# Three graph convolutions and an edge-filtered message product with layer norms

A Trainium2 kernel in raw Bass, and a series of changes to it. Each change is traced through the code, then its result is given.

The kernel runs as a sequence of blocks in which every engine has its own instruction stream and semaphores order the streams. In the layer block, each of three passes makes ITS = 135 iterations of U = 12 steps: the pool gathers rows of `h_d` into `msg`, the vector engine builds one-hot rows in `hot`, the tensor engine multiplies the two into one of six PSUM slots, and the vector engine adds the result to `agg`. The scalar engine copies gather indices into `idx` and, between steps, the engines compute an edge filter with Exp and Ln. A later block takes NB = 391 blocks of 512 edges through two-slot buffers: rows of `x1_d` are gathered into `hgat`, multiplied by the filter, transposed, and scanned into running products. The last block gathers the products at `last_row`, applies the final linear map and a shifted softplus, and normalizes.

## The inputs

The reference program's inputs, by name, type and shape:

~~~text
x: float32 [6250, 128]
src: int32 [200000]
dst: int32 [200000]
edge_attr_128: float32 [200000, 128]
edge_weight: float32 [200000]
L0_gnn_W1: float32 [128, 128]
L0_gnn_b1: float32 [128]
L0_gnn_W2: float32 [128, 128]
L0_gnn_b2: float32 [128]
L0_gnn_W3: float32 [128, 128]
L0_gnn_b3: float32 [128]
L1_gnn_W1: float32 [128, 128]
L1_gnn_b1: float32 [128]
L1_gnn_W2: float32 [128, 128]
L1_gnn_b2: float32 [128]
L1_gnn_W3: float32 [128, 128]
L1_gnn_b3: float32 [128]
~~~

## The kernel

This version passes the check below. Parts that the changes do not touch are left out, as marked.

~~~python
import math
import numpy as np
import concourse.bass as bass
from concourse import mybir
from contextlib import ExitStack
F32 = mybir.dt.float32
BF16 = mybir.dt.bfloat16
I32 = mybir.dt.int32
ALU = mybir.AluOpType
ACT = mybir.ActivationFunctionType
P = 128
N = 6250
E = 200000
D = 128
NT = -(-N // P)
NP = NT * P
NW = NT + 1
CH = -(-E // P)
C4 = 4
BLK = P * C4
NB = -(-E // BLK)
EP = NB * BLK
U = 12
H = U // 2
ITS = -(-(CH + NT) // U)
STEPS = ITS * U
ST = -(-STEPS // P)
FULL = E // BLK
TAIL = E - FULL * BLK
PADNODE = 8191
RT = NT + 1
HG = 17
HB = EP // P // HG
CUTOFF = 5.0
LN2 = 0.6931471805599453
SOFT_MAX = 18.0
EPS = 1e-5
DELTA = CUTOFF / (D - 1)
COEFF = -0.5 / (DELTA * DELTA)
def gnn(nc, x, src, dst, edge_attr, edge_weight, w1, b1, w2, b2, w3, b3, v1, c1, v2, c2, v3, c3, out):
    scratch = lambda name, shape, dt: nc.dram_tensor(name, shape, dt, kind="Internal").ap()
    src_d = scratch("src_padded", (EP,), I32)
    dst_d = scratch("dst_padded", (EP,), I32)
    prev_d = scratch("dst_of_previous_edge", (EP,), I32)
    wt_d = scratch("weight_padded", (EP,), F32)
    win_d = scratch("step_windows", (ST * P,), I32)
    row_d = scratch("row_starts", (RT * P,), F32)
    h_d = scratch("h_rows", (NP, D), F32)
    x1_d = scratch("x1_rows", (NP, D), F32)
    g_d = scratch("edge_filter", (EP, D), F32)
    run_d = scratch("running_products", (EP + 1, D), F32)
    ONES_ROW = EP
# ... lines 53 to 55 left out
    with outer:
        sb_in = lambda stack: (lambda name, shape, dt=F32: stack.enter_context(nc.sbuf_tensor(name, shape, dt)))
        sb = sb_in(outer)
        sem = lambda name: outer.enter_context(nc.semaphore(name))
# ... lines 60 to 72 left out
        banks = [outer.enter_context(nc.psum_tensor(f"bank{i}", [P, 512], F32)) for i in range(8)]
        with ExitStack() as ph:
# ... lines 75 to 82 left out
            with nc.Block() as block:
                @block.gpsimd
                def _(pool):
                    nc.gpsimd.memset(pad_i[:], PADNODE)
                    nc.gpsimd.memset(lead_i[:], -1)
                    nc.gpsimd.memset(ones_row[:], 1.0)
                    nc.gpsimd.memset(pad_w[:], 0.0).then_inc(s_pads, 1)
                    nc.gpsimd.iota(iota_i[:], [[1, P]], base=0, channel_multiplier=0)
                    nc.gpsimd.iota(pcol_i[:], [[1, 1]], base=0, channel_multiplier=1).then_inc(s_iota, 1)
                @block.vector
                def _(dve):
                    dve.wait_ge(s_iota, 1)
                    nc.vector.tensor_copy(iota_f[:], iota_i[:])
                    nc.vector.tensor_copy(pcol[:], pcol_i[:]).then_inc(s_const, 1)
                    dve.wait_ge(s_const, 1)
                    nc.vector.tensor_scalar(ident[:], iota_f[:], pcol[:, 0:1], None, ALU.is_equal)
                @block.sync
                def _(sp):
                    sp.dma_start(src_d[0:E].rearrange("(a b) -> a b", a=16),
                                 src.rearrange("(a b) -> a b", a=16)).then_inc(s_copied, 16)
                    for ap in (dst_d[0:E], prev_d[1:E + 1]):
                        sp.dma_start(ap.rearrange("(a b) -> a b", a=16),
                                     dst.rearrange("(a b) -> a b", a=16)).then_inc(s_copied, 16)
                    sp.dma_start(wt_d[0:E].rearrange("(a b) -> a b", a=16),
                                 edge_weight.rearrange("(a b) -> a b", a=16)).then_inc(s_copied, 16)
                    sp.wait_ge(s_pads, 1)
                    row = lambda ap: ap.rearrange("(a b) -> a b", a=1)
                    sp.dma_start(row(src_d[E:EP]), pad_i[:, 0:EP - E]).then_inc(s_copied, 16)
                    sp.dma_start(row(dst_d[E:EP]), pad_i[:, 0:EP - E]).then_inc(s_copied, 16)
                    sp.dma_start(row(prev_d[E + 1:EP]), pad_i[:, 0:EP - E - 1]).then_inc(s_copied, 16)
                    sp.dma_start(row(prev_d[0:1]), lead_i[:]).then_inc(s_copied, 16)
                    sp.dma_start(row(wt_d[E:EP]), pad_w[:, 0:EP - E]).then_inc(s_copied, 16)
                    sp.dma_start(run_d[ONES_ROW:ONES_ROW + 1, :], ones_row[:]).then_inc(s_copied, 16)
                    sp.wait_ge(s_copied, 10 * 16)
        with ExitStack() as ph:
            sbt = sb_in(ph)
            CR = EP // P
# ... lines 120 to 152 left out
            with nc.Block() as block:
                @block.sync
                def _(sp):
                    with nc.allow_non_contiguous_dma(reason="first dst of every chunk"):
                        sp.dma_start(first_i[:], dst_rows[:, 0:1].rearrange("c o -> o c")).then_inc(s_first, 16)
                    sp.wait_ge(s_win, 1)
                    with nc.allow_non_contiguous_dma(reason="small table"):
                        sp.dma_start(win_d.rearrange("(t p) -> p t", p=P), win_i[:]).then_inc(s_wind, 16)
                    sp.wait_ge(s_wind, 16)
                    sp.dma_start(windows[:], win_d.rearrange("(a b) -> a b", a=1)).then_inc(s_winl, 16)
                    sp.wait_ge(s_rs, 1)
                    with nc.allow_non_contiguous_dma(reason="small table"):
                        sp.dma_start(row_d.rearrange("(t p) -> p t", p=P), start_f[:]).then_inc(s_rsd, 16)
                    sp.wait_ge(s_rsd, 16)
                    rows = row_d.rearrange("(a b) -> a b", a=1)
                    sp.dma_start(norm_dst[:, :], rows[:, 1:NP + 1].to_broadcast([P, NP])).then_inc(s_rb, 16)
                    with nc.allow_non_contiguous_dma(reason="small table"):
                        sp.dma_start(end_f[:], row_d[1:NP + 1].rearrange("(t p) -> p t", p=P)).then_inc(s_rb, 16)
                    sp.wait_ge(s_winl, 16)
                    sp.wait_ge(s_rb, 32)
                @block.gpsimd
                def _(pool):
                    nc.gpsimd.iota(chunk_no[:], [[1, CR]], base=0, channel_multiplier=0)
                    nc.gpsimd.iota(number_i[:], [[P, RT]], base=0, channel_multiplier=1).then_inc(s_num, 1)
                    pool.wait_ge(s_start, 1)
                    nc.gpsimd.partition_broadcast(start_b[:], start_r[:])
                    nc.gpsimd.partition_broadcast(first_b[:], first_r[:]).then_inc(s_bc, 1)
                    pool.wait_ge(s_chunk, 1)
                    for t in range(ST):
                        for rows, table in ((srows, src_rows), (drows, dst_rows)):
                            pool.indirect_dma_start(out=rows[:, t, :], out_offset=None, in_=table,
                                                    in_offset=bass.IndirectOffsetOnAxis(ap=chunk_i[:, t:t + 1], axis=0)
                                                    ).then_inc(s_srows, 16)
                    pool.wait_ge(s_rowc, 1)
                    for t in range(RT):
                        if t >= 2:
                            pool.wait_ge(s_rowused, t - 1)
                        pool.indirect_dma_start(out=nrows[:, t % 2, :], out_offset=None, in_=dst_rows,
                                                in_offset=bass.IndirectOffsetOnAxis(ap=rowc_i[:, t:t + 1], axis=0)
                                                ).then_inc(s_nrows[t % 2], 16)
                @block.vector
                def _(dve):
# ... lines 195 to 203 left out
                    nc.vector.tensor_copy(number[:], number_i[:])
                    nc.vector.tensor_tensor(start_r[:], first_w[:], chunk_no[:], ALU.add).then_inc(s_start, 1)
                    dve.wait_ge(s_bc, 1)
                    dve.wait_ge(s_start, 1)
# ... lines 208 to 226 left out
                    for g in range(2 * ST):
                        t, dstside = g // 2, g % 2
                        dve.wait_ge(s_tp, g + 1)
                        table = steps_dst if dstside else steps_src
                        nc.vector.tensor_copy(table[:, t * P:(t + 1) * P], banks[g % 8][:, 0:P]).then_inc(s_tpc, 1)
                    dve.wait_ge(s_tpc, 2 * ST)
                    nc.vector.tensor_copy(steps_src[:, STEPS:STEPS + H], steps_src[:, 0:H])
# ... lines 234 to 239 left out
                    nc.vector.scalar_tensor_tensor(start_f[:], rowc_f[:], float(P), inrow[:], ALU.mult,
                                                   ALU.add).then_inc(s_rs, 1)
                    dve.wait_ge(s_rs, 1)
                    dve.wait_ge(s_rb, 32)
# ... lines 244 to 264 left out
                def _(act):
                    act.wait_ge(s_deg, 1)
                    nc.scalar.activation(norm_dst[:], norm_dst[:], ACT.Sqrt)
                @block.tensor
                def _(pe):
                    pe.wait_ge(s_rel, 1)
                    for g in range(2 * ST):
                        rows = drows if g % 2 else srows
                        if g >= 8:
                            pe.wait_ge(s_tpc, g - 7)
                        nc.tensor.transpose(banks[g % 8][:, 0:P], rows[:, g // 2, :].bitcast(F32),
                                            ident[:]).then_inc(s_tp, 1)
        with ExitStack() as ph:
            sbt = sb_in(ph)
            TB = -(-NB // P)
# ... lines 280 to 289 left out
            with nc.Block() as block:
                @block.sync
                def _(sp):
                    views = ((b_src, src_d), (b_dst, dst_d), (b_prev, prev_d),
                             (b_wt, wt_d))
                    for t in range(TB):
                        r = rows_of(t)
                        for tile, flat in views:
                            sp.dma_start(tile[0:r, t, :], flat[t * P * BLK:(t * P + r) * BLK].rearrange(
                                "(b e) -> b e", e=BLK)).then_inc(s_b, 16)
                    sp.wait_ge(s_b, 4 * TB * 16)
# ... lines 301 to 334 left out
                def _(act):
                    act.wait_ge(s_ang, 1)
                    for t in range(TB):
                        r = rows_of(t)
                        nc.scalar.activation(b_ang[0:r, t, :], b_ang[0:r, t, :], ACT.Sin, bias=half_pi[0:r, :],
                                             scale=-math.pi / CUTOFF).then_inc(s_sin, 1)
                @block.tensor
                def _(pe):
                    pe.wait_ge(s_rdy, 1)
                    for g in range(3 * TB):
                        t, r = g // 3, rows_of(g // 3)
                        if g >= 8:
                            pe.wait_ge(s_t2c, g - 7)
                        tile = (b_src[:].bitcast(F32), b_dst[:].bitcast(F32), b_ang[:])[g % 3]
                        for c in range(C4):
                            last = nc.tensor.transpose(banks[g % 8][:, c * P:c * P + r],
                                                       tile[0:r, t, :].rearrange("b (e c) -> b c e", c=C4)[:, c, :],
                                                       ident[0:r, 0:r])
                        last.then_inc(s_t2, 1)
        with ExitStack() as ph:
            sbt = sb_in(ph)
            CR = EP // P
            part_i = sbt("part_i", [P, CR], I32)
            low = sbt("low", [P, CR], BF16)
            high = sbt("high", [P, CR], BF16)
            iota_b = sbt("iota_b", [P, P], BF16)
            zero_b = sbt("zero_b", [P, P], BF16)
            hot_low = sbt("hot_low", [P, 2, HG, P], BF16)
            hot_high = sbt("hot_high", [P, 2, HG, NT], BF16)
            counts = banks[0][:, 0:NT]
            s_l3, s_parts, s_low, s_hist, s_sqrt = (sem(n) for n in
                ("s_l3", "s_parts", "s_hot_bins", "s_hist", "s_sqrt"))
            srcs = edge_src[:].rearrange("p b c -> p (b c)")
            with nc.Block() as block:
                @block.vector
                def _(dve):
                    links = [0]
                    def link(ins):
                        links[0] += 1
                        ins.then_inc(s_l3, 1)
                        dve.wait_ge(s_l3, links[0])
                    link(nc.vector.tensor_scalar(part_i[:], srcs, P - 1, None, ALU.bitwise_and))
                    link(nc.vector.tensor_copy(low[:], part_i[:]))
                    link(nc.vector.tensor_scalar(part_i[:], srcs, 7, None, ALU.arith_shift_right))
                    nc.vector.tensor_copy(iota_b[:], iota_f[:])
                    nc.vector.memset(zero_b[:], 0.0)
                    link(nc.vector.tensor_copy(high[:], part_i[:]))
                    nc.vector.tensor_scalar(srcs, srcs, float(N - 1), None, ALU.min).then_inc(s_parts, 1)
                    with dve.Fori(0, HB // 2) as i:
                        for j in range(2):
# ... lines 385 to 395 left out
                def _(pe):
                    pe.wait_ge(s_parts, 1)
                    nc.tensor.matmul(counts, zero_b[:], zero_b[:, 0:NT], start=True, stop=False).then_inc(s_hist, 2)
                    with pe.Fori(0, HB // 2) as i:
                        for j in range(2):
                            pe.wait_ge(s_low, i * 2 + (j + 1))
                            for g in range(HG):
                                last = nc.tensor.matmul(counts, hot_low[:, j, g, :], hot_high[:, j, g, :],
                                                        start=False, stop=False)
                            last.then_inc(s_hist, 1)
                    nc.tensor.matmul(counts, zero_b[:], zero_b[:, 0:NT], start=False, stop=True).then_inc(s_hist, 1)
                @block.scalar
                def _(act):
                    act.wait_ge(s_sqrt, 1)
                    nc.scalar.activation(norm_src[:], norm_src[:], ACT.Sqrt)
        x_sb = sb("x_sb", [P, NT, D])
        with ExitStack() as ph:
# ... lines 413 to 418 left out
            idx = sbt("idx", [P, U], I32)
            msg = sbt("msg", [P, U, D])
            hot = sbt("hot", [P, U, P])
            v1_sb, v2_sb = sbt("v1_sb", [D, D]), sbt("v2_sb", [D, D])
# ... lines 423 to 425 left out
            ones_r = sbt("ones_r", [1, P])
            center = sbt("center", [P, 1])
            halves = sbt("halves", [P, 1])
            dist = sbt("dist", [P, BLK])
            sq = sbt("sq", [P, BLK])
            basis = sbt("basis", [P, BLK])
            t1, e1, s1 = sbt("t1", [P, BLK]), sbt("e1", [P, BLK]), sbt("s1", [P, BLK])
            t2, e2 = sbt("t2", [P, BLK]), sbt("e2", [P, BLK])
            y2 = sbt("y2", [P, C4, D])
            ef = sbt("ef", [P, C4, D])
            g_out = sbt("g_out", [P, C4, D])
            ps1, ps2 = banks[2], banks[3]
            slots = banks[0:2] + banks[4:8]
            s_x, s_w, s_cst, s_xt, s_xtc = (sem(n) for n in ("s_x", "s_w", "s_cst", "s_xt", "s_xtc"))
            s_hp, s_hc, s_hst = sem("s_h_in_psum"), sem("s_h_copied"), sem("s_h_stored")
            s_zero, s_scaled, s_relu = sem("s_agg_zeroed"), sem("s_agg_scaled"), sem("s_x_ready")
            s_idx, s_half = sem("s_idx_ready"), sem("s_half_begun")
            s_gat = [sem(f"s_gathered{u}") for u in range(U)]
            s_hot, s_mm, s_acc = sem("s_hot_ready"), sem("s_summed"), sem("s_accumulated")
            s_dist, s_sqr, s_bas, s_z1, s_t1, s_e1, s_l1, s_s1 = (sem(n) for n in (
                "s_dist_in", "s_squared", "s_basis", "s_z1", "s_t1", "s_e1", "s_l1", "s_s1"))
            s_z2, s_t2_, s_e2, s_l2_, s_y2, s_ef, s_g, s_gst = (sem(n) for n in (
                "s_z2", "s_t2_", "s_e2", "s_l2_", "s_y2", "s_ef_in", "s_g_ready", "s_g_stored"))
            s_ft, s_ln, s_bn, s_rv, s_sd, s_x1, s_x1d = (sem(n) for n in (
                "s_back", "s_resid", "s_moments", "s_recip", "s_rstd", "s_x1", "s_x1d"))
            mom = sbt("mom", [P, NT, 2])
            stat = sbt("stat", [P, NT, 6])
            rstd = sbt("rstd", [P, NT])
            HGRP = 4
            groups = [(a, min(a + HGRP, NT)) for a in range(0, NT, HGRP)]
            NG = len(groups)
            filters = [ITS, ITS, FULL - 2 * ITS]
            XCH = 7
            XW = NP // XCH
# ... lines 460 to 464 left out
            with nc.Block() as block:
# ... lines 466 to 490 left out
                    sp.dma_start(dist[:], wt_row[:, FULL * BLK:EP].to_broadcast([P, BLK])).then_inc(s_dist, 16)
                    sp.wait_ge(s_g, FULL)
                    sp.dma_start(g_rows[:, FULL - 1], g_out[:]).then_inc(s_gst, 16)
                    sp.wait_ge(s_g, FULL + 1)
                    sp.dma_start(ef[0:TAIL // C4], edge_attr[FULL * BLK:E, :].rearrange("(p c) d -> p c d", c=C4)
                                 ).then_inc(s_ef, 16)
                    sp.wait_ge(s_g, FULL + 2)
                    sp.dma_start(g_rows[:, FULL], g_out[:]).then_inc(s_gst, 16)
                    sp.wait_ge(s_gst, 16 * (FULL + 2))
                @block.gpsimd
                def _(pool):
                    for k in range(3):
                        pool.wait_ge(s_hst, 16 * XCH * (k + 1))
                        with pool.Fori(0, ITS) as it:
                            for u in range(U):
                                if u % H == 0:
                                    pool.wait_ge(s_idx, it * 2 + (2 * ITS * k + u // H + 1))
                                    pool.sem_inc(s_half, 1)
                                pool.indirect_dma_start(
                                    out=msg[:, u, :], out_offset=None, in_=h_d,
                                    in_offset=bass.IndirectOffsetOnAxis(ap=idx[:, u:u + 1], axis=0)
                                ).then_inc(s_gat[u], 16)
                @block.scalar
                def _(act):
                    def copy_idx(step, half, done):
                        act.wait_ge(s_mm, done)
                        nc.scalar.copy(idx[:, half * H:(half + 1) * H],
                                       steps_src[:, bass.ds(step, H)]).then_inc(s_idx, 1)
                    def basis_of(b):
                        act.wait_ge(s_dist, b * 16 + 16)
                        nc.scalar.activation(sq[:], dist[:], ACT.Square, bias=center[:]).then_inc(s_sqr, 1)
                        act.wait_ge(s_sqr, b + 1)
                        nc.scalar.activation(basis[:], sq[:], ACT.Exp, scale=COEFF).then_inc(s_bas, 1)
                    def soft(b, t, e, s_in, s_exp, s_out):
                        act.wait_ge(s_in, b + 1)
                        nc.scalar.activation(e[:], t[:], ACT.Exp).then_inc(s_exp, 1)
                        act.wait_ge(s_exp, b + 1)
                        nc.scalar.activation(t[:], e[:], ACT.Ln, bias=halves[:], scale=0.5).then_inc(s_out, 1)
                    act.wait_ge(s_cst, 1)
                    act.wait_ge(s_mm, U)
                    nc.scalar.copy(idx[:, 0:H], steps_src[:, 0:H]).then_inc(s_idx, 1)
                    for k in range(3):
                        for j in range(XCH):
                            a, b = j * NT // XCH, (j + 1) * NT // XCH
                            act.wait_ge(s_hc, NG * k + -(-b // HGRP))
                            act.dma_start(h_rows[:, a:b, :], hs[:, a:b, :]).then_inc(s_hst, 16)
                        if k == 2:
                            act.wait_ge(s_hst, 16 * XCH * 3)
                            act.dma_start(x_sb[:, 0:NT - 1, :], x[0:(NT - 1) * P, :].rearrange(
                                "(t p) d -> p t d", p=P)).then_inc(s_x, 16)
                            act.dma_start(x_sb[0:N - (NT - 1) * P, NT - 1, :], x[(NT - 1) * P:N, :]).then_inc(s_x, 16)
                        def iteration(it, filtered):
                            copy_idx(it * U + H, 1, it * U + (STEPS * k + U))
                            if filtered:
                                b = it + ITS * k
                                basis_of(b)
                                soft(b, t1, e1, s_t1, s_e1, s_l1)
                            copy_idx(it * U + U, 0, it * U + (STEPS * k + U + H))
                            if filtered:
                                soft(b, t2, e2, s_t2_, s_e2, s_l2_)
                        with act.Fori(0, filters[k]) as it:
                            iteration(it, True)
                        if filters[k] < ITS:
                            with act.Fori(filters[k], ITS) as it:
                                iteration(it, False)
                        for j in range(XCH):
                            act.wait_ge(s_scaled, XCH * k + j + 1)
                            nc.scalar.activation(xT[:, j * XW:(j + 1) * XW], agg[:, j * XW:(j + 1) * XW],
                                                 ACT.Relu if k < 2 else ACT.Identity, bias=bs[k][:]
                                                 ).then_inc(s_relu, 1)
                    basis_of(FULL)
                    soft(FULL, t1, e1, s_t1, s_e1, s_l1)
                    soft(FULL, t2, e2, s_t2_, s_e2, s_l2_)
                    act.wait_ge(s_rv, 1)
                    nc.scalar.activation(rstd[:], rstd[:], ACT.Sqrt).then_inc(s_sd, 1)
                    for j in range(XCH):
                        act.wait_ge(s_x1, j + 1)
                        act.dma_start(x1_rows[:, 7 * j:7 * j + 7, :], x_sb[:, 7 * j:7 * j + 7, :]).then_inc(s_x1d, 16)
                    act.wait_ge(s_x1d, 16 * XCH)
                @block.tensor
                def _(pe):
                    def z1(b):
                        pe.wait_ge(s_bas, b + 1)
                        nc.tensor.matmul(ps1[:], v1_sb[:], basis[:], start=True, stop=True).then_inc(s_z1, 1)
                    def z2(b):
                        pe.wait_ge(s_s1, b + 1)
                        nc.tensor.matmul(ps2[:], ones_r[:], c2_row[:].rearrange("p c d -> p (c d)"),
                                         start=True, stop=False)
                        s1_c = s1[:].rearrange("f (e c) -> f c e", c=C4)
# ... lines 580 to 585 left out
                    pe.wait_ge(s_w, 16 * 13)
                    pe.sem_inc(s_mm, U)
                    for g, (a, b) in enumerate(groups):
                        if g >= 2:
                            pe.wait_ge(s_xtc, g - 1)
                        for t in range(a, b):
                            last = nc.tensor.transpose(banks[4 + g % 2][:, (t - a) * P:(t - a + 1) * P], x_sb[:, t, :],
                                                       ident[:])
                        last.then_inc(s_xt, 1)
                    pe.wait_ge(s_xtc, NG)
                    for k in range(3):
                        if k:
                            pe.wait_ge(s_relu, XCH * k)
                        for g, (a, b) in enumerate(groups):
                            if g >= 2:
                                pe.wait_ge(s_hc, NG * k + g - 1)
                            for t in range(a, b):
                                last = nc.tensor.matmul(banks[4 + g % 2][:, (t - a) * D:(t - a + 1) * D],
                                                        xT[:, t * P:(t + 1) * P], ws[k][:], start=True, stop=True)
                            last.then_inc(s_hp, 1)
                        def iteration(it, filtered):
                            for u in range(U):
                                pe.wait_ge(s_gat[u], it * 16 + 16 * (ITS * k + 1))
                                if u % H == 0:
                                    pe.wait_ge(s_hot, it * 2 + (2 * ITS * k + u // H + 1))
                                pe.wait_ge(s_acc, it * U + (STEPS * k + u + 1))
                                nc.tensor.matmul(slots[u % H][:, 0:P], msg[:, u, :],
                                                 hot[:, u, :], start=True, stop=True).then_inc(s_mm, 1)
                                if filtered and u == 0:
                                    z1(it + ITS * k)
                                if filtered and u == 5:
                                    z2(it + ITS * k)
                        with pe.Fori(0, filters[k]) as it:
                            iteration(it, True)
                        if filters[k] < ITS:
                            with pe.Fori(filters[k], ITS) as it:
                                iteration(it, False)
                    z1(FULL)
                    z2(FULL)
                    pe.wait_ge(s_relu, XCH * 3)
                    for g, (a, b) in enumerate(groups):
                        if g >= 2:
                            pe.wait_ge(s_ln, g - 1)
                        for t in range(a, b):
                            last = nc.tensor.transpose(banks[4 + g % 2][:, (t - a) * P:(t - a + 1) * P],
                                                       xT[:, t * P:(t + 1) * P], ident[:])
                        last.then_inc(s_ft, 1)
                @block.vector
                def _(dve):
# ... lines 635 to 642 left out
                    for g, (a, b) in enumerate(groups):
                        dve.wait_ge(s_xt, g + 1)
                        nc.vector.tensor_copy(xT[:, a * P:b * P], banks[4 + g % 2][:, 0:(b - a) * P]).then_inc(s_xtc, 1)
                    def min1(b):
                        dve.wait_ge(s_z1, b + 1)
                        nc.vector.tensor_scalar(t1[:], ps1[:], c1_sb[:], SOFT_MAX, ALU.add, ALU.min).then_inc(s_t1, 1)
                    def max1(b):
                        dve.wait_ge(s_l1, b + 1)
# ... lines 651 to 655 left out
                    def max2(b):
                        dve.wait_ge(s_l2_, b + 1)
                        nc.vector.scalar_tensor_tensor(y2[:].rearrange("p c d -> p (c d)"), ps2[:], -LN2, t2[:],
                                                       ALU.add, ALU.max).then_inc(s_y2, 1)
                    def weigh(b, loads, stores):
                        dve.wait_ge(s_y2, b + 1)
# ... lines 662 to 668 left out
                    for k in range(3):
                        if k:
                            dve.wait_ge(s_relu, XCH * k)
                            dve.wait_ge(s_hst, 16 * XCH * k)
                        nc.vector.memset(agg[:], 0.0).then_inc(s_zero, 1)
                        dve.wait_ge(s_zero, k + 1)
                        for g, (a, b) in enumerate(groups):
                            dve.wait_ge(s_hp, NG * k + g + 1)
                            nc.vector.tensor_tensor(
                                hs[:, a:b, :], banks[4 + g % 2][:, 0:(b - a) * D].rearrange("p (t d) -> p t d", d=D),
                                norm_src[:, a:b].unsqueeze(2).to_broadcast([P, b - a, D]), ALU.mult).then_inc(s_hc, 1)
                        def iteration(it, filtered):
                            blk = it + ITS * k
                            wins = [dve.value_load(windows[0:1, bass.ds(it * U + u, 1)], min_val=0, max_val=NW - 1)
                                    for u in range(U)]
                            for half in range(2):
                                dve.wait_ge(s_mm, it * U + (STEPS * k + (half + 1) * H))
                                nc.vector.tensor_tensor(
                                    hot[:, half * H:(half + 1) * H, :],
                                    steps_dst[:, bass.ds(it * U + half * H, H)].unsqueeze(2).to_broadcast([P, H, P]),
                                    iota_f[:].unsqueeze(1).to_broadcast([P, H, P]), ALU.is_equal).then_inc(s_hot, 1)
                            for u in range(U):
                                dve.wait_ge(s_mm, it * U + (STEPS * k + U + u + 1))
                                dve.wait_ge(s_acc, it * U + (STEPS * k + H + u))
                                into = agg[:, bass.ds(wins[u] * P, P)]
                                nc.vector.tensor_tensor(into, into, slots[u % H][:, 0:P], ALU.add).then_inc(s_acc, 1)
                                if filtered:
                                    if u == 1:
                                        min1(blk)
                                    if u == 4:
                                        max1(blk)
                                    if u == 6:
                                        min2(blk)
                                    if u == 9:
                                        max2(blk)
                                        weigh(blk, blk * 16 + 16, blk * 16 + 16)
                        with dve.Fori(0, filters[k]) as it:
                            iteration(it, True)
                        if filters[k] < ITS:
                            with dve.Fori(filters[k], ITS) as it:
                                iteration(it, False)
                        dve.wait_ge(s_acc, STEPS * (k + 1) + H)
                        for j in range(XCH):
                            part = agg[:, j * XW:(j + 1) * XW]
                            nc.vector.tensor_tensor(part, part, norm_dst[:, j * XW:(j + 1) * XW],
# ... lines 714 to 727 left out
                    for g, (a, b) in enumerate(groups):
                        dve.wait_ge(s_ft, g + 1)
                        nc.vector.tensor_tensor(x_sb[:, a:b, :], x_sb[:, a:b, :],
                                                banks[4 + g % 2][:, 0:(b - a) * D].rearrange("p (t d) -> p t d", d=D),
                                                ALU.add).then_inc(s_ln, 1)
                    dve.wait_ge(s_ln, NG)
                    for t in range(NT):
# ... lines 735 to 740 left out
                    dve.wait_ge(s_bn, 2)
                    nc.vector.tensor_scalar(rstd[:], mom[:, :, 1], EPS, None, ALU.add).then_inc(s_bn, 1)
                    dve.wait_ge(s_bn, 3)
                    nc.vector.reciprocal(rstd[:], rstd[:]).then_inc(s_rv, 1)
# ... lines 745 to 750 left out
        with ExitStack() as ph:
            sbt = sb_in(ph)
            R = 2
            idx = sbt("idx4", [P, R, C4], I32)
            hgat = sbt("hgat", [P, R, C4, D])
            filt = sbt("filt", [P, R, C4, D])
            u_same = sbt("u_same", [P, R, C4, D])
            u_first = sbt("u_first", [P, R, C4, D])
            first_sb = sbt("first_sb", [P, R, BLK])
            run = sbt("run", [P, R, BLK])
            run_out = sbt("run_out", [P, R, C4, D])
            psame, pfirst, prun = banks[0:2], banks[2:4], banks[4:6]
            s_i, s_u, s_ts, s_fc, s_sc, s_tr, s_ro = (sem(n) for n in (
                "s_index4", "s_factors", "s_factors_T", "s_first_copied", "s_scanned", "s_run_T", "s_run_out"))
            s_turn = sem("s_gathers_begun")
            s_fi = [sem(f"s_filt_in{r}") for r in range(R)]
            s_gt = [[sem(f"s_hgat{r}_{c}") for c in range(C4)] for r in range(R)]
            s_rst = [sem(f"s_run_stored{r}") for r in range(R)]
            g_rows = g_d.rearrange("(b p c) d -> p b c d", c=C4, p=P)
            run_rows = run_d[0:EP, :].rearrange("(b p c) d -> p b c d", c=C4, p=P)
            LOOPS = (NB - 1) // R
            assert LOOPS * R == NB - 1
            with nc.Block() as block:
                @block.sync
                def _(sp):
                    def load(b, r):
                        sp.wait_ge(s_u, b + 1)
                        sp.dma_start(filt[:, r].unsqueeze(1), g_rows[:, bass.ds(b, 1)]).then_inc(s_fi[r], 16)
                    with sp.Fori(0, LOOPS) as i:
                        for r in range(R):
                            load(i * R + r, r)
                    load(NB - 1, 0)
                @block.gpsimd
                def _(pool):
                    def gather(b, r):
                        pool.wait_ge(s_i, b + 1)
                        pool.sem_inc(s_turn, 1)
                        for c in range(C4):
                            pool.indirect_dma_start(out=hgat[:, r, c, :], out_offset=None, in_=x1_d,
                                                    in_offset=bass.IndirectOffsetOnAxis(ap=idx[:, r, c:c + 1], axis=0)
                                                    ).then_inc(s_gt[r][c], 16)
                    with pool.Fori(0, LOOPS) as i:
                        for r in range(R):
                            gather(i * R + r, r)
                    gather(NB - 1, 0)
                @block.scalar
                def _(act):
                    def copy_idx(b, r):
                        act.wait_ge(s_u, b + 1)
                        nc.scalar.copy(idx[:, r:r + 1, :], edge_src[:, bass.ds(b, 1), :]).then_inc(s_i, 1)
                    def copy_first(b, r):
                        act.wait_ge(s_ts, b + 1)
                        act.wait_ge(s_sc, b + 1)
                        nc.scalar.copy(first_sb[:, r, :], pfirst[r][:]).then_inc(s_fc, 1)
                    def copy_run(b, r, stored):
# ... lines 806 to 809 left out
                        act.dma_start(run_rows[:, bass.ds(b, 1)], run_out[:, r].unsqueeze(1)).then_inc(s_rst[r], 16)
                    act.sem_inc(s_rst[0], 16)
                    act.sem_inc(s_rst[1], 16)
                    copy_idx(0, 0)
                    copy_idx(1, 1)
# ... lines 815 to 829 left out
                def _(pe):
                    def turn(b, r):
                        pe.wait_ge(s_u, b + 3)
                        pe.wait_ge(s_sc, b + 1)
                        for bank, fac in ((pfirst[r], u_first), (psame[r], u_same)):
# ... lines 835 to 861 left out
                def _(dve):
                    same = edge_same[:].rearrange("p b c -> p (b c)")
                    first = edge_first[:].rearrange("p b c -> p (b c)")
                    def factors(b, r, nth):
# ... lines 866 to 868 left out
                        for out_, mask in ((u_same, same), (u_first, first)):
                            for c in range(C4):
                                last = nc.vector.scalar_tensor_tensor(
                                    out_[:, r, c, :], hgat[:, r, c, :], mask[:, bass.ds(b * C4 + c, 1)],
                                    filt[:, r, c, :], ALU.mult, ALU.mult)
                        last.then_inc(s_u, 1)
                    def scan(b, r, initial):
                        dve.wait_ge(s_fc, b + 1)
                        nc.vector.tensor_tensor_scan(run[:, r, :], psame[r][:], first_sb[:, r, :], initial,
                                                     ALU.mult, ALU.add).then_inc(s_sc, 1)
                    dve.sem_inc(s_u, 2)
                    dve.sem_inc(s_sc, 2)
# ... lines 881 to 904 left out
        with ExitStack() as ph:
# ... lines 906 to 920 left out
            with nc.Block() as block:
                @block.sync
                def _(sp):
                    sp.dma_start(v3_sb[:], v3).then_inc(s_w5, 16)
                    sp.dma_start(c3_row[:], c3.rearrange("(a b) -> a b", a=1)).then_inc(s_w5, 16)
                    for j in range(7):
                        sp.wait_ge(s_y, j + 1)
                        a, b = 7 * j, 7 * j + 7
                        full = min(b, NT - 1)
                        sp.dma_start(out[a * P:full * P, :].rearrange("(t p) d -> p t d", p=P),
                                     x_sb[:, a:full, :]).then_inc(s_out, 16)
                    sp.dma_start(out[(NT - 1) * P:N, :], x_sb[0:N - (NT - 1) * P, NT - 1, :]).then_inc(s_out, 16)
                    sp.wait_ge(s_out, 16 * 8)
                @block.gpsimd
                def _(pool):
                    nc.gpsimd.memset(ones_r[:], 1.0)
                    nc.gpsimd.memset(halves[:], 0.5).then_inc(s_w5, 1)
                    for t in range(NT):
                        pool.indirect_dma_start(out=prod[:, t, :], out_offset=None, in_=run_d,
                                                in_offset=bass.IndirectOffsetOnAxis(ap=last_row[:, t:t + 1], axis=0)
                                                ).then_inc(s_pg, 16)
                @block.tensor
                def _(pe):
                    pe.wait_ge(s_w5, 33)
                    pe.wait_ge(s_pg, 16 * NT)
                    for g, (a, b) in enumerate(groups):
                        if g >= 2:
                            pe.wait_ge(s_ptc, g - 1)
                        for t in range(a, b):
                            last = nc.tensor.transpose(banks[g % 2][:, (t - a) * P:(t - a + 1) * P], prod[:, t, :],
                                                       ident[:])
                        last.then_inc(s_pt, 1)
                        pe.wait_ge(s_ptc, g + 1)
                        if g >= 2:
                            pe.wait_ge(s_zc, g - 1)
                        for t in range(a, b):
                            z = banks[2 + g % 2][:, (t - a) * D:(t - a + 1) * D]
                            nc.tensor.matmul(z, ones_r[:], c3_row[:], start=True, stop=False)
                            last = nc.tensor.matmul(z, prodT[:, g % 2, (t - a) * P:(t - a + 1) * P], v3_sb[:],
                                                    start=False, stop=True)
                        last.then_inc(s_z, 1)
                @block.scalar
                def _(act):
                    act.wait_ge(s_zc, NG)
                    for j in range(7):
                        part = zmin[:, 7 * j:7 * j + 7, :]
                        nc.scalar.activation(part, part, ACT.Exp).then_inc(s_ex, 1)
                        act.wait_ge(s_ex, j + 1)
                        nc.scalar.activation(part, part, ACT.Ln, bias=halves[:], scale=0.5).then_inc(s_lg, 1)
                    act.wait_ge(s_q5, 1)
                    nc.scalar.activation(rstd[:], rstd[:], ACT.Sqrt).then_inc(s_r5, 1)
                @block.vector
                def _(dve):
                    for g, (a, b) in enumerate(groups):
# ... lines 975 to 981 left out
                        nc.vector.tensor_scalar(zmin[:, a:b, :], z, SOFT_MAX, None, ALU.min)
                        nc.vector.tensor_scalar(zall[:, a:b, :], z, -LN2, None, ALU.add).then_inc(s_zc, 1)
                    dve.wait_ge(s_zc, NG)
                    for j in range(7):
# ... lines 986 to 988 left out
                        dve.wait_ge(s_l5, 2 * j + 1)
                        nc.vector.tensor_tensor(x_sb[:, sl, :], x_sb[:, sl, :], zall[:, sl, :], ALU.add).then_inc(s_l5, 1)
                        dve.wait_ge(s_l5, 2 * j + 2)
                        for t in range(7 * j, 7 * j + 7):
# ... lines 993 to 998 left out
                    dve.wait_ge(s_l5, 16)
                    nc.vector.tensor_scalar(rstd[:], mom[:, :, 1], EPS, None, ALU.add).then_inc(s_l5, 1)
                    dve.wait_ge(s_l5, 17)
                    nc.vector.reciprocal(rstd[:], rstd[:]).then_inc(s_q5, 1)
# ... lines 1003 to 1008 left out
_INS = ["x", "src", "dst", "edge_attr_128", "edge_weight",
        "L0_gnn_W1", "L0_gnn_b1", "L0_gnn_W2", "L0_gnn_b2", "L0_gnn_W3", "L0_gnn_b3",
        "L1_gnn_W1", "L1_gnn_b1", "L1_gnn_W2", "L1_gnn_b2", "L1_gnn_W3", "L1_gnn_b3"]
def kernel(**inputs):
# ... lines 1013 to 1016 left out
    for name in _INS:
        a = np.ascontiguousarray(inputs[name])
        arrays[f"in_{name}"] = a
        args.append(nc.dram_tensor(f"in_{name}", a.shape, mybir.dt.from_np(a.dtype), kind="ExternalInput").ap())
    res = nc.dram_tensor("out_x", (N, D), F32, kind="ExternalOutput").ap()
# ... lines 1022 to 1025 left out
~~~

## The check

Each version is built for the chip and then run in the instruction-level simulator with its race detector on. The run must end, and the outputs must be finite and agree with the reference within bounds. A version can fail by a data race (a PSUM bank conflict among them), a semaphore race, a deadlock, NaN or inf, wrong values, a read of memory that it has not written, or a refusal by the build. The simulator fills memory that was never written with NaN and refuses most reads of bytes that still belong to an earlier tile.

## Change 1, to the kernel above

~~~diff
--- before.py
+++ after.py
@@ -762,7 +762,6 @@
             psame, pfirst, prun = banks[0:2], banks[2:4], banks[4:6]
             s_i, s_u, s_ts, s_fc, s_sc, s_tr, s_ro = (sem(n) for n in (
                 "s_index4", "s_factors", "s_factors_T", "s_first_copied", "s_scanned", "s_run_T", "s_run_out"))
-            s_turn = sem("s_gathers_begun")
             s_fi = [sem(f"s_filt_in{r}") for r in range(R)]
             s_gt = [[sem(f"s_hgat{r}_{c}") for c in range(C4)] for r in range(R)]
             s_rst = [sem(f"s_run_stored{r}") for r in range(R)]
@@ -784,8 +783,9 @@
                 def _(pool):
                     def gather(b, r):
                         pool.wait_ge(s_i, b + 1)
-                        pool.sem_inc(s_turn, 1)
+                        pool.wait_ge(s_u, b + 1)
                         for c in range(C4):
+                            pool.wait_ge(s_x1d, 16 * XCH)
                             pool.indirect_dma_start(out=hgat[:, r, c, :], out_offset=None, in_=x1_d,
                                                     in_offset=bass.IndirectOffsetOnAxis(ap=idx[:, r, c:c + 1], axis=0)
                                                     ).then_inc(s_gt[r][c], 16)
~~~

The change drops `s_turn` and its `sem_inc`, makes `gather` wait on `s_u` as well as `s_i`, and puts a wait on `s_x1d` before each indirect gather from `x1_d`. Two things are to be checked: whether `s_u` at `b + 1` means that `factors` has finished with the `hgat` slot being overwritten, and whether `s_x1d` still holds `16 * XCH` in this later block.

`dve.sem_inc(s_u, 2)` starts `s_u` at 2, and `factors` adds one on the last of its eight `scalar_tensor_tensor` instructions. `pool.wait_ge(s_u, b + 1)` thus needs b - 1 finished calls, blocks 0 to b - 2. Gather b fills slot b % 2 of R = 2, last read for block b - 2. The vector queue is strict FIFO, so the counted instruction stands behind the other seven reads of that slot. `copy_idx` makes the same wait on `s_u` before it adds to `s_i`, and the gathers that block b - 2 needs stand earlier in the pool's stream, so no circle forms.

In the layer block the scalar engine issues XCH = 7 stores through `x1_rows`, each adding 16 to `s_x1d`: 112 in all, awaited by its own last line. `sem` enters every semaphore on `outer`, which is still open here, and `wait_ge` only compares, so 112 serves all 391 × 4 gathers. The removed `pool.sem_inc(s_turn, 1)` was an increment and held back no gather, and no printed line waits on `s_turn`.

Verdict: it passes the check.

Result: the version passed the check.

## Change 2, to the kernel above

~~~diff
--- before.py
+++ after.py
@@ -435,7 +435,6 @@
             ef = sbt("ef", [P, C4, D])
             g_out = sbt("g_out", [P, C4, D])
             ps1, ps2 = banks[2], banks[3]
-            slots = banks[0:2] + banks[4:8]
             s_x, s_w, s_cst, s_xt, s_xtc = (sem(n) for n in ("s_x", "s_w", "s_cst", "s_xt", "s_xtc"))
             s_hp, s_hc, s_hst = sem("s_h_in_psum"), sem("s_h_copied"), sem("s_h_stored")
             s_zero, s_scaled, s_relu = sem("s_agg_zeroed"), sem("s_agg_scaled"), sem("s_x_ready")
@@ -609,7 +608,8 @@
                                 if u % H == 0:
                                     pe.wait_ge(s_hot, it * 2 + (2 * ITS * k + u // H + 1))
                                 pe.wait_ge(s_acc, it * U + (STEPS * k + u + 1))
-                                nc.tensor.matmul(slots[u % H][:, 0:P], msg[:, u, :],
+                                slot = u % H
+                                nc.tensor.matmul(banks[slot // 3][:, (slot % 3) * P:(slot % 3 + 1) * P], msg[:, u, :],
                                                  hot[:, u, :], start=True, stop=True).then_inc(s_mm, 1)
                                 if filtered and u == 0:
                                     z1(it + ITS * k)
@@ -691,7 +691,10 @@
                                 dve.wait_ge(s_mm, it * U + (STEPS * k + U + u + 1))
                                 dve.wait_ge(s_acc, it * U + (STEPS * k + H + u))
                                 into = agg[:, bass.ds(wins[u] * P, P)]
-                                nc.vector.tensor_tensor(into, into, slots[u % H][:, 0:P], ALU.add).then_inc(s_acc, 1)
+                                slot = u % H
+                                nc.vector.tensor_tensor(into, into,
+                                                        banks[slot // 3][:, (slot % 3) * P:(slot % 3 + 1) * P],
+                                                        ALU.add).then_inc(s_acc, 1)
                                 if filtered:
                                     if u == 1:
                                         min1(blk)
~~~

The change drops `slots` and packs the six per-step sums into `banks[0]` and `banks[1]`, three 128-column slices to a bank. Two things are to be checked: whether no matmul writes one slice while the vector engine reads another slice of the same bank, and whether a `start=True` matmul into one slice leaves the finished sums in its neighbours intact until they are added to `agg`.

With `slot = u % H`, steps u = 0, 1 and 2 write columns 0:128, 128:256 and 256:384 of `banks[0]`. `pe.sem_inc(s_mm, U)` starts `s_mm` at 12. In the first iteration the add for u = 0 waits for `s_mm` at 13, which the first matmul alone supplies, and for `s_acc` at H + 0 = 6. The matmuls for u = 1 and u = 2 need `s_acc` only at 2 and 3; their `s_gat[u]` waits are fed by the pool, and `z1` ahead of them by the scalar engine.

So the tensor engine can write columns 256:384 while the vector engine reads columns 0:128, and no line orders the two. By the Trainium skill's page "PSUM — Partial Sum Buffer", accesses collide per bank and 32-partition quadrant even at disjoint columns, and both accesses span all four quadrants.

At the second place, each `start=True, stop=True` matmul is a complete group. The flag clears written-bits over the bank and no data, so neighbouring sums would survive it. The unordered read and write of bank 0 remain, a race that harms a chip as well.

Verdict: it fails with a data race.

Result: the version failed with a data race.

~~~text
PsumBankConflict: PSUM bank conflict (core 0): DVE READ(bank0) and the earlier PE WRITE(bank0) both use PSUM bank 0, partitions 0-31, and nothing orders them: the earlier instruction is PE instruction #1742 and engine DVE is only synchronized with PE instructions through #1739. Two engines may not access one 2048-byte PSUM bank within the same 32-partition quadrant at the same time, reads included and whether or not their bytes overlap (here partitions 0-127 on PE and 0-127 on DVE): the bank is one single-ported RAM per partition and the hardware does not arbitrate. On trn2 the NEFF runs to completion and NRT reports TRAINIUM_NC_ERROR_TYPE_PSUM_COLLISION (NRT_EXEC_COMPLETED_WITH_ERR, code 1004), a colliding read can return corrupted data and a colliding Activation or DVE write is mostly dropped; measured for every pairing of a PE write, an Activation read or write and a DVE read or write in one block, clean across quadrants and across banks. Order the two with a semaphore wait, or put them on different banks. (neuron-cc's scheduler fences such pairs, in a pass concourse does not run; Tile serializes the accesses to each PSUM bank.)
[cut]
~~~

## Change 3, to the kernel above

~~~diff
--- before.py
+++ after.py
@@ -500,12 +500,12 @@
                 @block.gpsimd
                 def _(pool):
                     for k in range(3):
-                        pool.wait_ge(s_hst, 16 * XCH * (k + 1))
                         with pool.Fori(0, ITS) as it:
                             for u in range(U):
                                 if u % H == 0:
                                     pool.wait_ge(s_idx, it * 2 + (2 * ITS * k + u // H + 1))
-                                    pool.sem_inc(s_half, 1)
+                                pool.wait_ge(s_mm, it * U + (STEPS * k + u + 1))
+                                pool.wait_ge(s_hst, 16 * XCH * (k + 1))
                                 pool.indirect_dma_start(
                                     out=msg[:, u, :], out_offset=None, in_=h_d,
                                     in_offset=bass.IndirectOffsetOnAxis(ap=idx[:, u:u + 1], axis=0)
~~~

The change removes the `s_half` increment, moves the `s_hst` wait from the head of each pass to each gather, and adds a wait on `s_mm` before each gather. Two things are to be checked: whether `s_mm` at the awaited count means that the last matmul reading `msg[:, u, :]` has finished, and whether every gather follows both its `idx` copy and the pass's stores to `h_d`.

`pe.sem_inc(s_mm, U)` starts `s_mm` at 12, and each step's matmul adds one on completion. For step n = STEPS * k + it * U + u the new wait asks for n + 1, so steps 0 to n - 12 are done, since matmuls complete in program order. STEPS = 1620 = 135 × 12, so step n - 12 has the same u and is the previous reader of `msg[:, u, :]`. The wait closes no circle: before adding to `s_idx`, the scalar engine has itself seen `s_mm` at n0 + 6 for the first half and n0 + 12 for the second, n0 being the iteration's first step.

The `s_idx` waits ask for 270k + 2it + 1 and + 2. The copy before the passes gives 1 and each iteration adds 2, so the counts name the half's own copy; u = 1 to 5 and 7 to 11 follow in the pool's stream. No printed line waits on `s_half`. Each pass's 7 stores bring `s_hst` up by 112, and `16 * XCH * (k + 1)` now stands directly before every gather. Those stores precede the scalar engine's loop and need no gather of their pass.

Verdict: it passes the check.

Result: the version passed the check.

## Change 4, on top of change 1

~~~diff
--- before.py
+++ after.py
@@ -782,10 +782,11 @@
                 @block.gpsimd
                 def _(pool):
                     def gather(b, r):
-                        pool.wait_ge(s_i, b + 1)
-                        pool.wait_ge(s_u, b + 1)
                         for c in range(C4):
                             pool.wait_ge(s_x1d, 16 * XCH)
+                            if c == 0:
+                                pool.wait_ge(s_i, b + 1)
+                                pool.wait_ge(s_u, b + 1)
                             pool.indirect_dma_start(out=hgat[:, r, c, :], out_offset=None, in_=x1_d,
                                                     in_offset=bass.IndirectOffsetOnAxis(ap=idx[:, r, c:c + 1], axis=0)
                                                     ).then_inc(s_gt[r][c], 16)
~~~

The change moves the waits on `s_i` and `s_u` inside the loop over `c`, where they run only for `c == 0` and after the wait on `s_x1d`. Two things are to be checked: whether the gathers for `c` from 1 to 3 stay ordered behind the `s_i` and `s_u` waits, and whether the gather for `c == 0` stays ordered behind the completed stores to `x1_d`.

`for c in range(C4)` unrolls while the stream is built, so each `gather` emits the waits on `s_x1d`, `s_i` and `s_u`, then gather 0, then three pairs of an `s_x1d` wait and a gather. The Trainium skill's page "DMA: Bandwidth & Descriptors" states that a semaphore wait happens on the issuing sequencer before dispatch. Gathers 1 to 3 are therefore issued only after the waits ahead of gather 0. Those waits cover all four columns: `copy_idx` fills `idx[:, r:r+1, :]` in one copy, and `s_u`, seeded with 2, reaches b + 1 when `factors` has read all four `hgat[:, r, c, :]` of block b - 2. Each of the 195 × 2 + 1 = 391 blocks runs them again.

For `c == 0` the first wait is `pool.wait_ge(s_x1d, 16 * XCH)`, 112, the sum of seven stores at 16 each. The two waits after it can only delay the gather further. The scalar engine's last line in the layer block awaited the same 112, so meeting it first withholds nothing from the engines that raise `s_i` and `s_u`.

Verdict: it passes the check.

Result: the version passed the check.
